# A change to a kernel

A Trainium2 kernel in raw Bass. Each change is traced through the code before it is run; then its result is given, and at the end why.

## The inputs

From the reference program:

~~~python
kernel_name = 'mk_seq_preln_d1_jaxref_r8_dae108'
_drawn_inputs = setup_inputs
def setup_inputs(seed: int=0):
    np.random.seed(seed)
    _w = jnp.asarray
    def _L0_attn_setup():
        import jax, jax.numpy as jnp
        import numpy as np
        HIDDEN = 512
        HEADS = 32
        D_K = HIDDEN // HEADS
        key = jax.random.key(seed)
        ks = jax.random.split(key, 5)
        scale = 1.0 / np.sqrt(HIDDEN)
        x = jax.random.normal(ks[0], (2, 256, HIDDEN), dtype=jnp.float32)
        w_q = jax.random.uniform(ks[1], (HIDDEN, HIDDEN), jnp.float32, -scale, scale)
        w_k = jax.random.uniform(ks[2], (HIDDEN, HIDDEN), jnp.float32, -scale, scale)
        w_v = jax.random.uniform(ks[3], (HIDDEN, HIDDEN), jnp.float32, -scale, scale)
        w_o = jax.random.uniform(ks[4], (HIDDEN, HIDDEN), jnp.float32, -scale, scale)
        return {'x': x, 'w_q': w_q, 'w_k': w_k, 'w_v': w_v, 'w_o': w_o}
    _L0_attn_in = _L0_attn_setup()
    def _L0_ffn_setup():
        import jax, jax.numpy as jnp
        import numpy as np
        H, F, E, K = (512, 800, 8, 2)
        B, S = (1, 64)
        key = jax.random.key(seed)
        k0, k1, k2, k3, k4 = jax.random.split(key, 5)
        x = jax.random.normal(k0, (B, S, H), dtype=jnp.float32)
        gate_w = jax.random.normal(k1, (E, H), dtype=jnp.float32) * 0.02
        w1 = jax.random.normal(k2, (E, F, H), dtype=jnp.float32) * 0.02
        w3 = jax.random.normal(k3, (E, F, H), dtype=jnp.float32) * 0.02
        w2 = jax.random.normal(k4, (E, H, F), dtype=jnp.float32) * 0.02
        return {'x': x, 'gate_w': gate_w, 'w1': w1, 'w2': w2, 'w3': w3}
    _L0_ffn_in = _L0_ffn_setup()
    _d = {'L0_attn_x': _L0_attn_in['x'], 'L0_attn_w_q': _L0_attn_in['w_q'], 'L0_attn_w_k': _L0_attn_in['w_k'], 'L0_attn_w_v': _L0_attn_in['w_v'], 'L0_attn_w_o': _L0_attn_in['w_o'], 'L0_ffn_gate_w': _L0_ffn_in['gate_w'], 'L0_ffn_w1': _L0_ffn_in['w1'], 'L0_ffn_w2': _L0_ffn_in['w2'], 'L0_ffn_w3': _L0_ffn_in['w3']}
    _x0 = _d['L0_attn_x']
    _d['L0_attn_x'] = jax.random.normal(jax.random.fold_in(jax.random.key(seed), 1), (2, 512, 512), dtype=_x0.dtype)
    del _x0
    return _d
def setup_inputs(seed=0):
    import zlib
    import numpy as np
    out = dict(_drawn_inputs(seed))
    spreads = {}
    factors = {'L0_attn_w_q': 5.831,
     'L0_attn_w_k': 4.907,
     'L0_attn_w_v': 3.023,
     'L0_attn_w_o': 3.0,
     'L0_ffn_gate_w': 3.956,
     'L0_ffn_w1': 3.502,
     'L0_ffn_w2': 3.421,
     'L0_ffn_w3': 3.413}
    for name, (base, spread) in spreads.items():
        noise = np.random.default_rng([zlib.crc32(name.encode()), seed]).standard_normal(out[name].shape)
        drawn = base * np.exp(spread * noise) if base else spread * noise
        out[name] = jnp.asarray(drawn.astype(out[name].dtype))
    for name, factor in factors.items():
        out[name] = (out[name] * factor).astype(out[name].dtype)
    return out
~~~

## The kernel

This version passes the check below. Parts that the changes do not touch are left out, as marked.

~~~python
import concourse.bass as bass
from concourse import mybir
from contextlib import ExitStack
P = 128
B, S, HID = 2, 512, 512
NH, D = 32, 16
T = B * S
NT = T // P
TPB = S // P
HC = HID // P
E, F, TOPK = 8, 800, 2
FC = -(-F // P)
FTAIL = F - (FC - 1) * P
STACK = 3 * FTAIL
GH = 4
NG = B * NH // GH
UNITS = 8
PROD = 3
ROWS = PROD * D
MROW = 64 + ROWS
RING = 3
ROW = 100
SUBS = 3
CAP = SUBS * ROW
MT = (T * TOPK - E) // CAP + E
LT = -(-T * TOPK // CAP)
NSUB = MT * SUBS
RANKS = 1024
UNIT = 2 * HC * P
TUNIT = 2 * HC * FTAIL
NU = FC
LOADS = ((0, 2), (2, 4), (4, NU))
W13 = (FC - 1) * UNIT + TUNIT
PARTS = 5
EPS = 1e-5
def moe_layer(nc: bass.Bass, x, wq, wk, wv, wo, gw, w13, w2, w2t, out):
    f32, f32r, bf16 = mybir.dt.float32, mybir.dt.float32r, mybir.dt.bfloat16
    i32, u32 = mybir.dt.int32, mybir.dt.uint32
    ALU, ACT, AX = mybir.AluOpType, mybir.ActivationFunctionType, mybir.AxisListType
    xn2_dram = nc.dram_tensor("xn2_rows", [T, HID], f32, kind="Internal").ap()
    ctx = ExitStack()
    with ctx:
        def sem(name):
            return ctx.enter_context(nc.semaphore(name))
        def sb(c, name, shape, dt=f32):
            return c.enter_context(nc.sbuf_tensor(name, shape, dt))
# ... lines 47 to 54 left out
        e_of = sb(ctx, "e_of", [P, NT, E])
        e_before = sb(ctx, "e_before", [P, E, E])
        tile_of = sb(ctx, "tile_of", [P, MT, E])
        sub_of = sb(ctx, "sub_of", [P, NSUB])
        full_at = sb(ctx, "full_at", [P, E, T // CAP + 1])
        row_of = sb(ctx, "row_of", [P, ROW])
        token_parts = sb(ctx, "token_parts", [P, 2, TOPK, NT])
        dump_1 = sb(ctx, "dump_1", [P, MT, SUBS])
        gw_sb = sb(ctx, "gw_sb", [P, HC, E])
        proj = ExitStack()
        q_hi = sb(proj, "q_hi", [P, NT, S], f32r)
        q_lo = sb(proj, "q_lo", [P, NT, S], f32r)
        k_hi = sb(proj, "k_hi", [P, NT, S], f32r)
        k_lo = sb(proj, "k_lo", [P, NT, S], f32r)
        o_all = q_hi[:, :, :].bitcast(f32)
        wo_sb = q_lo[:, 0:HC, :].bitcast(f32)
        w_raw = [t[:, HC:2 * HC, :].bitcast(f32) for t in (q_lo, k_lo, k_hi)]
        att = ExitStack()
        q_shape, k_shape = [P, 2, 4, S], [P, 4, S]
        q0 = sb(att, "q_stack0", q_shape, f32r)
        k0 = sb(att, "k_stack0", k_shape, f32r)
        v_ones = sb(att, "v_ones", [P, NT, NH, D, 2])
        sum_rec = sb(att, "sum_rec", [P, 2, GH * S // P])
        rec_row = sb(att, "rec_row", [P, S])
        pro = ExitStack()
        w_hi, w_lo = zip(*((sb(pro, f"w{n}_hi", [P, HC, HID], f32r), sb(pro, f"w{n}_lo", [P, HC, HID], f32r))
                           for n in "qkv"))
        pro.close()
        q1 = sb(att, "q_stack1", q_shape, f32r)
        k1 = sb(att, "k_stack1", k_shape, f32r)
        q2 = sb(att, "q_stack2", q_shape, f32r)
        k2 = sb(att, "k_stack2", k_shape, f32r)
        qs, ks = (q0, q1, q2), (k0, k1, k2)
        pro = ExitStack()
        x_sb = sb(pro, "x_sb", [P, NT, HID])
        xnT_hi = sb(pro, "xnT_hi", [P, HC, S], f32r)
        xnT_lo = sb(pro, "xnT_lo", [P, HC, S], f32r)
        pro.close()
        probs_t = sb(att, "probs_t", [P, 2, GH, S])
        o_raw = sb(att, "o_raw", [P, 2, S])
        rec_all = sb(att, "rec_all", [P, S])
        o_norm = sb(att, "o_norm", [P, 2, S])
        att.close()
        proj.close()
        w13_hi = sb(ctx, "w13_hi", [P, W13], f32r)
        w13_lo = sb(ctx, "w13_lo", [P, W13], f32r)
        w2_hi = sb(ctx, "w2_hi", [P, FC, HID], f32r)
        x1 = sb(ctx, "x1", [P, NT, HID])
        xn2 = sb(ctx, "xn2", [P, NT, HID])
        xn2T = k_lo[:, 0:4, :].bitcast(f32).rearrange("p a (c t) -> p a c t", c=HC)
        w13_sb = sb(ctx, "w13_sb", [P, W13])
# ... lines 106 to 162 left out
        ps4 = ctx.enter_context(nc.psum_tensor("ps4", [P, 4, 512], f32))
        ps2 = ctx.enter_context(nc.psum_tensor("ps2", [P, 2, 512], f32))
        ps_o = ctx.enter_context(nc.psum_tensor("ps_o", [P, 512], f32))
        ps_m = ctx.enter_context(nc.psum_tensor("ps_m", [P, 512], f32))
        banks = [ps4[:, i, :] for i in range(4)] + [ps2[:, i, :] for i in range(2)] + [ps_o[:, :], ps_m[:, :]]
        NB = len(banks)
        s_x = [sem(f"s_x{b}") for b in range(B)]
# ... lines 170 to 176 left out
        s_xn = sem("s_xn")
        s_job = sem("s_job")
        s_ja = sem("s_ja")
        s_jd = sem("s_jd")
        s_stack = [sem(f"s_stack{r}") for r in range(RING)]
        s_row = [sem(f"s_row{r}") for r in range(4)]
        s_ones = sem("s_ones")
        s_sn = sem("s_sn")
        s_mx = sem("s_mx")
        s_mt = sem("s_mt")
# ... lines 187 to 216 left out
        N_CONST = 13
        jobs = []
        for b in range(B):
            jobs += [("t", b, i) for i in range(TPB)]
            jobs += [(kind, b, i) for kind in "qk" for i in range(HC)]
            jobs += [("v", b, i) for i in range(TPB)]
        n_of = {j: n for n, j in enumerate(jobs)}
        a_count = [n + 1 for n in range(len(jobs))]
        d_count, c = [], 0
        for j in jobs:
            c += j[0] in "tqk"
            d_count.append(c)
        nj = len(jobs) // B
        bank_of = [n % NB for n in range(nj)] + [(0, 1, 2, 3, 6)[n % 5] for n in range(nj)]
        job_bank = [banks[k] for k in bank_of]
        early = [divmod(n, 4 * TPB) for n in range(8 * TPB)]
        between = [[early.pop(0) for _ in range(0 if n < TPB - 1 else 2 + n % 2) if early] for n in range(nj)]
        def job_read(eng, n):
            if jobs[n][0] in "tqk":
                eng.wait_ge(s_jd, d_count[n])
            eng.wait_ge(s_ja, a_count[n])
        def head_at(g, j):
            at = (g // 2) % RING
            return qs[at][:, j % 2, 2 * (g % 2) + j // 2, :], ks[at][:, 2 * (g % 2) + j // 2, :]
        def scores_at(u2):
            j, qt = divmod(u2, TPB)
            return j, qt, (j % 2) * 8 + (j // 2) * TPB + qt
        turns = []
        for s in range(-2, NG):
            turns += [(s + 2, u2) for u2 in range(2)]
            turns += [(s + 1, "maxima")] * (s + 1 >= 0)
            turns += [(s + 2, u2) for u2 in range(2, 4 * TPB)]
        turns = [t for t in turns if t[0] < NG]
        turns += [(t, "projection") for t in range(TPB)] + [(t, "router") for t in range(NT)]
        max_banks = [ps2[:, 0, :], ps2[:, 1, :], ps_m[:, :]]
        turn_of = {t: n for n, t in enumerate(turns)}
        def tiles_taken(eng):
            eng.wait_ge(s_slot, 1)
            return eng.value_load(more_i[0:1, 0:1], min_val=0, max_val=MT - LT) + LT
        def unit_at(u):
            return u * UNIT, UNIT if u < NU - 1 else TUNIT
        y_banks = (ps2[:, 0, :], ps2[:, 1, :], ps_o[:, :])
        def rows_bank(i, m):
            return (ps_m[:, :], ps2[:, 0, :], ps2[:, 1, :])[m] if isinstance(i, int) and i == 0 else ps_m[:, :]
        def max_bank(g, what):
            return max_banks[turn_of[g, what] % 3]
        def max_bank_free(eng, g, what):
            n = turn_of[g, what] - 3
            if n >= 0:
                before, what = turns[n]
                if what in ("maxima", "projection", "router"):
                    eng.wait_ge({"maxima": s_mr, "projection": s_res, "router": s_t2e}[what], before + 1)
                else:
                    eng.wait_ge(s_mx, before * 16 + what + 1)
        block = ctx.enter_context(nc.Block())
        @block.sync
        def _(sp):
            x_t = x.rearrange("(n p) h -> p n h", p=P)
            for half, done in ((0, s_x[0]), (1, s_x_more)):
                at = slice(half * TPB // 2, (half + 1) * TPB // 2)
                sp.dma_start(x_sb[:, at, :], x_t[:, at, :]).then_inc(done, 16)
            for to, w, done in zip(w_raw, (wq, wk, wv), s_w):
                sp.dma_start(to, w.rearrange("p (c e) -> p c e", c=HC)).then_inc(done, 16)
            sp.dma_start(x_sb[:, TPB:NT, :], x_t[:, TPB:NT, :]).then_inc(s_x[1], 16)
            sp.wait_ge(s_zero, 3)
            for m in range(SUBS):
                sp.dma_start(out[T + m * P:T + (m + 1) * P, :], rec_row[:, :]).then_inc(s_init, 16)
            def ready(pair):
                if pair != 1:
                    sp.wait_ge(s_ones, 2 * min(pair + 1, RING))
                if pair >= RING:
                    sp.wait_ge(s_st, UNITS * (2 * (pair - RING) + 2))
                sp.wait_ge(s_jd, d_count[n_of["k", pair // HC, pair % HC]])
            def stack(pair, pars, kinds):
                at = pair % RING
                for par in pars:
                    for part, (qsrc, ksrc) in enumerate(((q_hi, k_hi), (q_lo, k_hi), (q_hi, k_lo))):
                        dst = slice(64 * par + D * part, 64 * par + D * (part + 1))
                        for kind in kinds:
                            to, frm = (qs[at][dst, par, :, :], qsrc) if kind == "q" else (ks[at][dst, :, :], ksrc)
                            sp.dma_start(to.bitcast(f32),
                                         frm[64 * par:64 * par + 64, pair, :].bitcast(f32)).then_inc(s_stack[at], 16)
            for s in range(-4, NG + 2):
                g = s + 1
                if 0 <= g < NG:
                    sp.wait_ge(s_mr, g + 1)
                    for par in range(2):
                        sp.dma_start(qs[(g // 2) % RING][MROW:MROW + 1, par, 2 * (g % 2):2 * (g % 2) + 2, :].bitcast(f32)
                                     .rearrange("a p (t c) -> a (p t) c", c=P),
                                     max_rows[8 * par:8 * par + 8, g % 2, :].bitcast(f32)).then_inc(s_row[g % 4], 16)
                g = s - 2
                if 0 <= g < NG:
                    sp.wait_ge(s_rc, g + 1)
                    if g >= 1:
                        sp.wait_ge(s_sh, g)
                    sp.dma_start(rec_row[1:P:2 * D, :], sum_rec[:, g % 2, :]).then_inc(s_rb, 16)
                g = s - 1
                if 0 <= g < NG:
                    sp.wait_ge(s_or, g + 1)
                    if g >= 2:
                        sp.wait_ge(s_rb, 16 * (g - 1))
                    sp.dma_start(sum_rec[:, g % 2, :], o_raw[1:P:2 * D, g % 2, :]).then_inc(s_so[g % 2], 16)
                if s in (-4, -3) or s >= 0:
                    pair = (s + 4) // 2
                    if pair < NG // 2:
                        if s % 2 == 0:
                            ready(pair)
                        stack(pair, [s % 2], "qk")
                elif s == -2:
                    sp.wait_ge(s_ones, 3)
                    ready(1)
                    stack(1, range(2), "q")
                elif s == -1:
                    sp.wait_ge(s_ones, 4)
                    stack(1, range(2), "k")
                g = s - 2
                if g >= 0:
                    sp.wait_ge(s_on, g + 1)
                    sp.dma_start(o_all[64 * (g % 2):64 * (g % 2) + 64, g // 2, :],
                                 o_norm[0:P:2, g % 2, :]).then_inc(s_oc[g % 2], 16)
                if g == 8:
                    sp.dma_start(wo_sb, wo.rearrange("p (c e) -> p c e", c=HC)).then_inc(s_wo, 16)
                    sp.dma_start(gw_sb[:, :, :], gw.rearrange("p (c e) -> p c e", c=HC)).then_inc(s_gw, 16)
                if s in (NG - 2, NG - 1):
                    b = s - (NG - 2)
                    sp.wait_ge(s_st, UNITS * (NG - 2))
                    sp.dma_start(x1[:, b * TPB:(b + 1) * TPB, :], x_t[:, b * TPB:(b + 1) * TPB, :]).then_inc(s_x[b], 16)
            sp.wait_ge(s_pv, TPB * NG)
            sp.wait_ge(s_on, NG)
            def of_tile(i):
                return (sp.value_load(tile_i[0:1, bass.ds(i, 1)], min_val=0, max_val=E - 1),
                        sp.value_load(new_i[0:1, bass.ds(i, 1)], min_val=0, max_val=1))
            def load13(q, e, cond):
                u0, u1 = LOADS[q]
                at = slice(unit_at(u0)[0], sum(unit_at(u1 - 1)))
                sp.dma_start(w13_sb[:, at], w13[bass.ds(e, 1), :, at].rearrange("a p n -> (a p) n"),
                             cond=cond).then_inc(s_w13[q], 16)
            def load2(e, cond):
                sp.dma_start(w2_sb[:, 0:FC - 1, :].rearrange("p c f -> p (c f)"),
                             w2[bass.ds(e, 1), :, :].rearrange("a p n -> (a p) n"), cond=cond).then_inc(s_w2, 16)
                sp.dma_start(w2_sb[0:STACK, FC - 1, :],
                             w2t[bass.ds(e, 1), :, :].broadcast_to([3, FTAIL, HID]), cond=cond).then_inc(s_w2, 16)
            def ahead(i):
                e, new = of_tile(i)
                for q, (_, u1) in enumerate(LOADS):
                    sp.wait_ge(s_lo13, NU * (i - 1) + u1)
                    load13(q, e, new)
                for h in range(3):
                    sp.wait_ge(s_lo2[h], i)
                load2(e, new)
# ... lines 367 to 383 left out
            ahead(1)
            n = tiles_taken(sp)
            with sp.Fori(1, MT - 1) as i:
                with sp.If(i < n - 1):
                    ahead(i + 1)
        @block.gpsimd
        def _(pool):
            pool.memset(ident[:, :], 0.0).then_inc(s_zero, 1)
            pool.memset(before_b[:, :], 1.0).then_inc(s_zero, 1)
            pool.memset(rec_row[:, :], 0.0).then_inc(s_zero, 1)
            pool.wait_ge(s_zero, 3)
            pool.affine_select(out=ident[:, :], in_=ident[:, :], compare_op=ALU.not_equal, fill=1.0,
                               base=0, pattern=[[-1, P]], channel_multiplier=1).then_inc(s_const, 1)
            pool.affine_select(out=before_b[:, :], in_=before_b[:, :], compare_op=ALU.is_gt, fill=0.0,
                               base=0, pattern=[[1, P]], channel_multiplier=-1).then_inc(s_const, 1)
            pool.memset(ones_b[:, :], 1.0).then_inc(s_const, 1)
            pool.memset(v_ones[:, :, :, :, 1], 1.0).then_inc(s_const, 1)
            def prepare(r):
                pool.memset(qs[r][:, :, :, :].bitcast(f32), 0.0).then_inc(s_ones, 1)
                pool.memset(ks[r][:, :, :].bitcast(f32), 1.0).then_inc(s_ones, 1)
            prepare(0)
            pool.iota(e_of[:, :, :], pattern=[[0, NT], [1, E]], base=0, channel_multiplier=0,
                      allow_small_or_imprecise_dtypes=True).then_inc(s_const, 1)
            pool.iota(tile_of[:, :, :], pattern=[[1, MT], [0, E]], base=0, channel_multiplier=0,
                      allow_small_or_imprecise_dtypes=True).then_inc(s_const, 1)
            pool.iota(row_of[:, :], pattern=[[1, ROW]], base=0, channel_multiplier=0,
                      allow_small_or_imprecise_dtypes=True).then_inc(s_const, 1)
            pool.iota(sub_of[:, :], pattern=[[1, NSUB]], base=0, channel_multiplier=0,
                      allow_small_or_imprecise_dtypes=True).then_inc(s_const, 1)
            pool.iota(full_at[:, :, :], pattern=[[0, E], [CAP, T // CAP + 1]], base=0, channel_multiplier=0,
                      allow_small_or_imprecise_dtypes=True).then_inc(s_const, 1)
            pool.iota(token_parts[:, 0, :, :], pattern=[[0, TOPK], [P, NT]], base=0, channel_multiplier=0,
                      allow_small_or_imprecise_dtypes=True).then_inc(s_const, 1)
            pool.iota(token_parts[:, 1, :, :], pattern=[[0, TOPK], [0, NT]], base=1, channel_multiplier=1,
                      allow_small_or_imprecise_dtypes=True).then_inc(s_const, 1)
            pool.iota(dump_1[:, :, :], pattern=[[0, MT], [P, SUBS]], base=T + 1, channel_multiplier=1,
                      allow_small_or_imprecise_dtypes=True).then_inc(s_const, 1)
            pool.memset(e_before[:, :, :], 1.0).then_inc(s_zt, 1)
            pool.wait_ge(s_zt, 1)
            pool.affine_select(out=e_before[:, :, :], in_=e_before[:, :, :], compare_op=ALU.is_gt, fill=0.0,
                               base=0, pattern=[[1, E], [-1, E]], channel_multiplier=0).then_inc(s_const, 1)
            pool.wait_ge(s_job, n_of["q", 1, HC - 1] + 1)
            pool.memset(q1[:, :, :, :].bitcast(f32), 0.0).then_inc(s_ones, 1)
            pool.wait_ge(s_job, n_of["k", 1, HC - 1] + 1)
            pool.memset(k1[:, :, :].bitcast(f32), 1.0).then_inc(s_ones, 1)
            pool.wait_ge(s_job, len(jobs))
            prepare(2)
            for g in range(NG):
                pool.wait_ge(s_sh, g + 1)
                if g >= 2:
                    pool.wait_ge(s_oc[g % 2], 16 * (g // 2))
                pool.tensor_tensor(o_norm[:, g % 2, :], o_raw[:, g % 2, :], rec_all[:, :],
                                   ALU.mult).then_inc(s_on, 1)
            pool.wait_ge(s_pv, TPB * NG)
            pool.memset(w2_sb[:, FC - 1, :], 0.0).then_inc(s_tail, 1)
            def rows_in(i, count):
                pool.tensor_copy(from_now[0:ROW, :], from_row[0:ROW, bass.ds(SUBS * i, SUBS)]).then_inc(s_now, 1)
                pool.wait_ge(s_now, count)
                pool.tensor_tensor(carrier[:, SUBS:], dump_1[:, 0, 0:1], dump_1[:, 0, 0:1], ALU.add)
                for m in range(SUBS):
                    pool.indirect_dma_start(
                        out=xg[0:ROW, m, :], out_offset=None, in_=xn2_dram[:, :],
                        in_offset=bass.IndirectOffsetOnAxis(ap=from_now[0:ROW, m:m + 1], axis=0)).then_inc(s_xg[m], 16)
            def add_rows(i, count):
                pool.tensor_copy(to_now[0:ROW, :], to_row[0:ROW, bass.ds(SUBS * i, SUBS)]).then_inc(s_now, 1)
                pool.wait_ge(s_now, count)
                for m in range(SUBS):
                    pool.wait_ge(s_ye, SUBS * i + m + 1)
                    pool.tensor_tensor(carrier[:, m:m + 1], dump_1[:, 0, 0:1], dump_1[:, 0, 0:1], ALU.add)
                    pool.indirect_dma_start(
                        out=out[:, :], out_offset=bass.IndirectOffsetOnAxis(ap=to_now[0:ROW, m:m + 1], axis=0),
                        in_=y_sb[0:ROW, m, :], in_offset=None, compute_op=ALU.add).then_inc(s_add[m], 16)
            def added(i):
                for m in range(SUBS):
                    pool.wait_ge(s_add[m], 16 * i)
            def step(i, more=True):
                if more:
                    pool.wait_ge(s_xt, SUBS * (i + 1))
                    rows_in(i + 1, 2 * i + 2)
                if not (isinstance(i, int) and i == 0):
                    added(i)
                add_rows(i, 2 * i + (3 if more else 2))
            pool.wait_ge(s_where, 1)
            pool.wait_ge(s_rows, 16 * B)
# ... lines 468 to 478 left out
        def _(pe):
            pe.wait_ge(s_const, 1)
            def three(o, x_hi, x_lo, w_hi, w_lo, start, stop):
                pe.matmul(o, x_hi, w_hi, start=start, stop=False)
                pe.matmul(o, x_hi, w_lo, start=False, stop=False)
                return pe.matmul(o, x_lo, w_hi, start=False, stop=stop)
            def pv(g, kc):
                if not 0 <= g < NG:
                    return
                pe.wait_ge(s_ex, UNITS * g + 2 * (kc + 1))
                if kc == 0 and g >= 1:
                    pe.wait_ge(s_or, g)
                for j in range(GH):
                    last = pe.matmul(ps_o[32 * j:32 * j + 32, :],
                                     v_ones[:, (g // 8) * TPB + kc, (g % 8) * GH + j, :, :].rearrange("p d o -> p (d o)"),
                                     probs_t[:, kc % 2, j, :], start=(kc == 0), stop=(kc == TPB - 1),
                                     tile_position=(0, 32 * j))
                last.then_inc(s_pv, 1)
            def max_t(g):
                pe.wait_ge(s_mx, 16 * (g + 1))
                max_bank_free(pe, g, "maxima")
                pe.transpose(max_bank(g, "maxima")[0:4 * GH, 0:P], neg_max[:, g % 2, :], ident[:, :]).then_inc(s_mt, 1)
            def key_max(g, u2):
                if g >= NG:
                    return
                j, qt, _ = scores_at(u2)
                q, k = head_at(g, j)
                max_bank_free(pe, g, u2)
                pe.matmul(max_bank(g, u2), q[0:MROW, qt * P:(qt + 1) * P],
                          k[0:MROW, :], start=True, stop=True).then_inc(s_sn, 1)
            def scores(g, u):
                if not 0 <= g < NG:
                    return
                n = g * UNITS + u
                if n >= 2:
                    pe.wait_ge(s_ex, n - 1)
                kc, half = divmod(u, 2)
                for c in range(2):
                    q, k = head_at(g, 2 * half + c)
                    last = pe.matmul(ps4[:, 2 * (n % 2) + c, :], k[0:MROW + 1, kc * P:(kc + 1) * P],
                                     q[0:MROW + 1, :], start=True, stop=True)
                last.then_inc(s_st, 1)
            for n, (kind, b, i) in enumerate(jobs):
                before = [m for m in range(n) if bank_of[m] == bank_of[n]]
                if before:
                    job_read(pe, before[-1])
                o = job_bank[n]
                if kind == "t":
                    pe.wait_ge(s_xn, b * TPB + i + 1)
                    for c in range(HC):
                        last = pe.transpose(o[:, c * P:(c + 1) * P], x_sb[:, b * TPB + i, c * P:(c + 1) * P], ident[:, :])
                else:
                    which = "qkv".index(kind)
                    pe.wait_ge(s_wl, which + 1)
                    pe.wait_ge(s_jd, d_count[n_of[("t", b, TPB - 1)]])
                    at = slice(i * P, (i + 1) * P)
                    for c in range(HC):
                        x2 = [t[:, c, :] for t in (xnT_hi, xnT_lo)]
                        w2 = [t[which][:, c, :] for t in (w_hi, w_lo)]
                        if kind == "v":
                            last = three(o, *(t[:, at] for t in x2), *w2, c == 0, c == HC - 1)
                        else:
                            last = three(o, *(t[:, at] for t in w2), *x2, c == 0, c == HC - 1)
                last.then_inc(s_job, 1)
                if b == 1:
                    if between[n - nj] and (0, 0) == between[n - nj][0]:
                        pe.wait_ge(s_ja, a_count[nj - 1])
                        pe.wait_ge(s_jd, d_count[nj - 1])
                        pe.wait_ge(s_stack[0], 16 * 12)
                    for g, u2 in between[n - nj]:
                        if (g, u2) == (1, 2):
                            max_t(0)
                        key_max(g, u2)
            pe.wait_ge(s_const, N_CONST)
            pe.wait_ge(s_ja, a_count[-1])
            pe.wait_ge(s_jd, d_count[-1])
            def project(o, t, c0, c1):
                b, qt = divmod(t, TPB)
                for c in range(c0, c1):
                    last = pe.matmul(o, o_all[:, b * HC + c, qt * P:(qt + 1) * P], wo_sb[:, c, :],
                                     start=(c == 0), stop=(c == HC - 1))
                return last
            def packed(n):
                for r in range(2):
                    pe.wait_ge(s_oc[r], 16 * n // 2)
            def projection(t):
                pe.wait_ge(s_wo, 16)
                packed(NG // B)
                max_bank_free(pe, t, "projection")
                project(max_bank(t, "projection"), t, 0, HC).then_inc(s_op, 1)
            for s in range(0, NG + 1):
                ga = s + 2
                if ga < NG and ga % 2 == 0:
                    pe.wait_ge(s_stack[(ga // 2) % RING], 16 * 12 * (ga // 2 // RING + 1))
                if 0 <= s < NG:
                    pe.wait_ge(s_row[s % 4], 32 * (s // 4 + 1))
                for p in range(TPB):
                    key_max(ga, 4 * p)
                    key_max(ga, 4 * p + 1)
                    if p < 2:
                        pv(s - 1, p + 2)
                    else:
                        pv(s, p - 2)
                    if p == 0 and 0 <= s + 1 < NG:
# ... lines 583 to 593 left out
            for t in range(TPB, NT):
                project(ps4[:, t % TPB, :], t, 0, HC - 1)
            packed(NG)
            for t in range(TPB, NT):
                project(ps4[:, t % TPB, :], t, HC - 1, HC).then_inc(s_op, 1)
            pe.wait_ge(s_gw, 16)
            pe.wait_ge(s_or, NG)
            for b in range(B):
                tiles = range(b * TPB, (b + 1) * TPB)
                for t in tiles:
                    pe.wait_ge(s_xn2, t + 1)
                    max_bank_free(pe, t, "router")
                    o = max_bank(t, "router")
                    for c in range(HC):
                        last = pe.transpose(o[:, c * P:(c + 1) * P], xn2[:, t, c * P:(c + 1) * P], ident[:, :])
                    last.then_inc(s_t2, 1)
                for t in tiles:
                    pe.wait_ge(s_t2e, t + 1)
                    for c in range(HC):
                        last = pe.matmul(ps_o[:, t * E:(t + 1) * E], xn2T[:, t % TPB, c, :], gw_sb[:, c, :],
                                         start=(c == 0), stop=(c == HC - 1))
                    last.then_inc(s_lg, 1)
            pe.wait_ge(s_pick, 1)
            pk = picks[:, :, :].rearrange("p t e -> p (t e)")
            for d in range(1, NT):
                pe.matmul(ps_m[:, d * E:NT * E], ones_b[:, :], pk[:, 0:(NT - d) * E],
                          start=(d == 1), stop=False, skip_group_check=True)
            pe.matmul(ps_m[:, 0:NT * E], before_b[:, :], pk, start=False, stop=True, skip_group_check=True)
            for t in range(NT):
                last = pe.matmul(ps2[:, 0, 0:E], ones_b[:, :], pk[:, t * E:(t + 1) * E],
                                 start=(t == 0), stop=(t == NT - 1))
            last.then_inc(s_rank, 1)
            for k in range(TOPK):
                pe.wait_ge(s_hot, k + 1)
                for t in range(NT):
                    last = pe.matmul(ps4[0:ROW, 0, 0:PARTS * NSUB], row_hot[:, k, t, :],
                                     of_slot[:, k, t, :, :].rearrange("p a m -> p (a m)"),
                                     start=(k == 0 and t == 0), stop=(k == TOPK - 1 and t == NT - 1))
            last.then_inc(s_inv, 1)
            def rows_in(i, m):
                pe.wait_ge(s_xg[m], 16 * (i + 1))
                first = isinstance(i, int) and i == 0
                if not first:
                    pe.wait_ge(s_xl, SUBS * i + m)
                for c in range(HC):
                    last = pe.transpose(rows_bank(i, m)[:, c * ROW:(c + 1) * ROW], xg[0:ROW, m, c * P:(c + 1) * P],
                                        ident[0:ROW, 0:ROW])
                last.then_inc(s_xt, 1)
            def up(i):
                first = isinstance(i, int) and i == 0
                pe.wait_ge(s_xl, SUBS * (i + 1))
                for u in range(NU):
# ... lines 646 to 649 left out
                    wide = size // (2 * HC)
                    pair = 2 * (u % 2)
                    if u < NU - 1:
                        for half, done in ((0, s_ug), (1, s_up)):
                            if u >= 2:
                                pe.wait_ge((s_silu, s_act)[half], NU * i + u - 1)
                            for c in range(HC):
                                w = slice(at + (half * HC + c) * wide, at + (half * HC + c + 1) * wide)
                                last = three(ps4[:, pair + half, 0:CAP], w13_hi[:, w], w13_lo[:, w], xgT_hi[:, c, :],
                                             xgT_lo[:, c, :], c == 0, c == HC - 1)
                            last.then_inc(done, 1)
                    else:
                        pe.wait_ge(s_silu, NU * i + u - 1)
                        for c in range(HC):
                            w = slice(at + 2 * c * wide, at + 2 * (c + 1) * wide)
                            last = three(ps4[0:2 * wide, pair, 0:CAP], w13_hi[:, w], w13_lo[:, w], xgT_hi[:, c, :],
                                         xgT_lo[:, c, :], c == 0, c == HC - 1)
                        last.then_inc(s_up, 1)
            def down(i, m):
                first = isinstance(i, int) and i == 0
                if not first:
                    pe.wait_ge(s_ye, SUBS * (i - 1) + m + 1)
                rows = slice(m * ROW, (m + 1) * ROW)
                for c in range(FC):
                    if m == 0 and c in (0, FC // 2):
# ... lines 675 to 677 left out
                    if c < FC - 1:
                        three(y_banks[m][0:ROW, :], act_hi[:, c, rows], act_lo[:, c, rows], w2_hi[:, c, :],
                              w2_lo[:, c, :], c == 0, False)
                    else:
                        if m == 0:
                            pe.wait_ge(s_lo2[2], i + 1)
                        pe.matmul(y_banks[m][0:ROW, :], act_hi[0:STACK, c, rows], w2_hi[0:STACK, c, :],
                                  start=False, stop=True).then_inc(s_down, 1)
            def step(i, more=True):
                up(i)
                for m in range(SUBS):
                    if more:
                        rows_in(i + 1, m)
                    down(i, m)
# ... lines 692 to 700 left out
        def _(a):
            def root(n, t0):
                a.wait_ge(s_var, n)
                a.activation(rstd[:, t0:t0 + TPB], rstd[:, t0:t0 + TPB], ACT.Sqrt).then_inc(s_std, 1)
            def weights(which):
                a.wait_ge(s_w[which], 16)
                a.activation(w_hi[which][:, :, :], w_raw[which], ACT.Copy).then_inc(s_wh, 1)
            def maxima(g):
                a.wait_ge(s_mt, g + 1)
                if g >= 2:
                    a.wait_ge(s_row[(g - 2) % 4], 32 * ((g - 2) // 4 + 1))
                a.activation(max_rows[:, g % 2, :], max_bank(g, "maxima")[0:4 * GH, 0:P], ACT.Copy).then_inc(s_mr, 1)
            root(1, 0)
            weights(0)
            for n, (kind, b, i) in enumerate(jobs):
                o = job_bank[n]
                if (kind, b, i) == ("q", 0, 0):
                    weights(1)
                    weights(2)
                    root(2, TPB)
                a.wait_ge(s_job, n + 1)
                if kind == "t":
                    a.activation(xnT_hi[:, :, i * P:(i + 1) * P], o.rearrange("p (c t) -> p c t", c=HC),
                                 ACT.Copy).then_inc(s_ja, 1)
                elif kind == "v":
                    a.activation(v_ones[:, b * TPB + i, :, :, 0], o.rearrange("p (h d) -> p h d", d=D),
                                 ACT.Copy).then_inc(s_ja, 1)
                else:
                    hi = q_hi if kind == "q" else k_hi
                    a.activation(hi[:, b * HC + i, :], o, ACT.Copy).then_inc(s_ja, 1)
                if b == 1 and (1, 2) in between[n - nj]:
                    maxima(0)
            for s in range(0, NG + 1):
                for u in range(UNITS):
# ... lines 735 to 744 left out
                    if 0 <= s < NG:
                        n = s * UNITS + u
                        kc, half = divmod(u, 2)
                        m = s * TPB + kc
                        if m >= 2 and half == 0:
                            a.wait_ge(s_pv, m - 1)
                        a.wait_ge(s_st, n + 1)
                        a.activation(probs_t[:, kc % 2, 2 * half:2 * half + 2, :], ps4[:, 2 * (n % 2):2 * (n % 2) + 2, :],
                                     ACT.Exp, scale=D ** -0.5).then_inc(s_ex, 1)
            for t in range(NT):
# ... lines 755 to 763 left out
            def split13(i, u):
                first = isinstance(i, int) and i == 0
                a.wait_ge(s_w13[min(u // 2, len(LOADS) - 1)], 16 * (i + 2))
                if not first:
                    a.wait_ge(s_up, NU * (i - 1) + u + 1)
                at = slice(unit_at(u)[0], sum(unit_at(u)))
                a.activation(w13_hi[:, at], w13_sb[:, at], ACT.Copy).then_inc(s_hi13, 1)
            def split2(i, h):
                a.wait_ge(s_w2, 32 * (i + 2))
                if not (isinstance(i, int) and i == 0):
                    a.wait_ge(s_down, SUBS * i)
                c = slice(FC // 2, FC) if h else slice(0, FC // 2)
                a.activation(w2_hi[:, c, :], w2_sb[:, c, :], ACT.Copy).then_inc(s_hi2, 1)
            def silu(i, u):
# ... lines 778 to 790 left out
                else:
                    a.activation(gate[:, u % 2, :], ps4[:, 2 * (u % 2), 0:CAP], ACT.Silu).then_inc(s_silu, 1)
            def inner_hi(i, u):
                a.wait_ge(s_act, NU * i + u + 1)
                if not (isinstance(i, int) and i == 0):
                    a.wait_ge(s_down, SUBS * i)
                if u < NU - 1:
                    a.activation(act_hi[:, u, :], act[:, u % 2, :], ACT.Copy).then_inc(s_ah, 1)
                else:
                    at = slice(FTAIL, 2 * FTAIL)
                    a.activation(act_hi[0:FTAIL, u, :], act[at, u % 2, :], ACT.Copy)
                    a.activation(act_hi[at, u, :], act[at, u % 2, :], ACT.Copy).then_inc(s_ah, 1)
            def rows_hi(i, m):
                a.wait_ge(s_xt, SUBS * i + m + 1)
                if not (isinstance(i, int) and i == 0):
                    a.wait_ge(s_up, NU * i)
                a.activation(xgT_hi[:, :, m * ROW:(m + 1) * ROW],
                             rows_bank(i, m)[:, 0:HC * ROW].rearrange("p (c t) -> p c t", c=HC), ACT.Copy).then_inc(s_xh, 1)
            def y_out(i, m):
                a.wait_ge(s_down, SUBS * i + m + 1)
                if not (isinstance(i, int) and i == 0):
                    a.wait_ge(s_add[m], 16 * i)
                a.activation(y_sb[0:ROW, m, :], y_banks[m][0:ROW, :], ACT.Copy,
                             scale=inv[0:ROW, 1, bass.ds(SUBS * i + m, 1)]).then_inc(s_ye, 1)
            def step(i, more=True):
                for u in range(NU):
                    silu(i, u)
# ... lines 818 to 841 left out
        def _(v):
            chain, norms = [0], [0]
            def link(ins):
                chain[0] += 1
                ins.then_inc(s_dve, 1)
                v.wait_ge(s_dve, chain[0])
            def norm(src, dst, t0, n, done, half=None):
                for t in range(t0, t0 + n):
                    if half is not None and t == t0 + n // 2:
                        v.wait_ge(half, 16)
                    ins = v.bn_stats(stats[:, t, :], src[:, t, :])
                link(ins)
# ... lines 854 to 864 left out
            def weights(which):
                v.wait_ge(s_wh, which + 1)
                v.tensor_tensor(w_lo[which][:, :, :], w_raw[which], w_hi[which][:, :, :].bitcast(f32),
                                ALU.subtract).then_inc(s_wl, 1)
            def norm_x(b):
                v.wait_ge(s_x[b], 16)
                norm(x_sb, lambda t: x_sb[:, t, :], b * TPB, TPB, s_xn, None if b else s_x_more)
            def maximum(g, u2):
                _, _, col = scores_at(u2)
                v.wait_ge(s_sn, g * 16 + u2 + 1)
                v.tensor_reduce(neg_max[:, g % 2, col:col + 1], max_bank(g, u2), AX.X, ALU.max,
                                negate=True).then_inc(s_mx, 1)
            norm_x(0)
            weights(0)
# ... lines 879 to 896 left out
            def residual(t):
                v.wait_ge(s_x[t // TPB], 32)
                v.wait_ge(s_op, t + 1)
                o = max_bank(t, "projection") if t < TPB else ps4[:, t % TPB, :]
                v.tensor_tensor(x1[:, t, :], o, x1[:, t, :], ALU.add).then_inc(s_res, 1)
# ... lines 902 to 998 left out
            def split13(i, u):
                v.wait_ge(s_hi13, NU * i + u + 1)
                if not (isinstance(i, int) and i == 0):
                    v.wait_ge(s_up, NU * (i - 1) + u + 1)
                at = slice(unit_at(u)[0], sum(unit_at(u)))
                v.tensor_tensor(w13_lo[:, at], w13_sb[:, at], w13_hi[:, at].bitcast(f32),
                                ALU.subtract).then_inc(s_lo13, 1)
# ... lines 1006 to 1015 left out
            def split2(i, h):
                v.wait_ge(s_hi2, 2 * i + h + 1)
                if not (isinstance(i, int) and i == 0):
                    v.wait_ge(s_down, SUBS * i)
                c = slice(FC // 2, FC - 1) if h else slice(0, FC // 2)
                v.tensor_tensor(w2_lo[:, c, :], w2_sb[:, c, :], w2_hi[:, c, :].bitcast(f32),
                                ALU.subtract).then_inc(s_lo2[h], 1)
                if h:
                    at = slice(FTAIL, 2 * FTAIL)
                    v.tensor_tensor(w2_hi[at, FC - 1, :], w2_sb[at, FC - 1, :], w2_hi[at, FC - 1, :].bitcast(f32),
                                    ALU.subtract).then_inc(s_lo2[2], 1)
            def rows_lo(i, m):
                v.wait_ge(s_xh, SUBS * i + m + 1)
                if not (isinstance(i, int) and i == 0):
                    v.wait_ge(s_up, NU * i)
                at = slice(m * ROW, (m + 1) * ROW)
                v.tensor_tensor(xgT_lo[:, :, at], rows_bank(i, m)[:, 0:HC * ROW].rearrange("p (c t) -> p c t", c=HC),
                                xgT_hi[:, :, at].bitcast(f32), ALU.subtract).then_inc(s_xl, 1)
            def gated(i, u):
# ... lines 1035 to 1041 left out
                if u < NU - 1:
                    v.tensor_tensor(act[:, u % 2, :], gate[:, u % 2, :], ps4[:, pair + 1, 0:CAP], ALU.mult).then_inc(s_act, 1)
                else:
                    at = slice(FTAIL, 2 * FTAIL)
                    v.tensor_tensor(act[at, u % 2, :], gate[at, u % 2, :], ps4[at, pair, 0:CAP], ALU.mult).then_inc(s_act, 1)
            def inner_lo(i, u):
                v.wait_ge(s_ah, NU * i + u + 1)
                if not (isinstance(i, int) and i == 0):
                    v.wait_ge(s_down, SUBS * i)
                if u < NU - 1:
                    v.tensor_tensor(act_lo[:, u, :], act[:, u % 2, :], act_hi[:, u, :].bitcast(f32),
                                    ALU.subtract).then_inc(s_al, 1)
                else:
                    at = slice(FTAIL, 2 * FTAIL)
                    v.tensor_tensor(act_hi[2 * FTAIL:STACK, u, :], act[at, u % 2, :], act_hi[at, u, :].bitcast(f32),
                                    ALU.subtract).then_inc(s_al, 1)
            def step(i, more=True):
                for u in range(NU):
                    gated(i, u)
# ... lines 1061 to 1082 left out
def kernel(L0_attn_x, L0_attn_w_q, L0_attn_w_k, L0_attn_w_v, L0_attn_w_o,
# ... lines 1084 to 1087 left out
    def rows_first(w_t):
        r, n = w_t.shape
        return np.ascontiguousarray(w_t.reshape(r // P, P, n).transpose(1, 0, 2).reshape(P, -1))
# ... lines 1091 to 1113 left out
    args = [nc.dram_tensor(k, a.shape, mybir.dt.from_np(a.dtype), kind="ExternalInput").ap() for k, a in arrays.items()]
    args.append(nc.dram_tensor("out", (T + SUBS * P, HID), mybir.dt.float32, kind="ExternalOutput").ap())
# ... lines 1116 to 1119 left out
~~~

## The check

Each version is built for the chip and then run in the instruction-level simulator with its race detector on. The run must end, and the outputs must be finite and agree with the reference within bounds. A version can fail by a data race, a semaphore race, a deadlock, NaN or inf, wrong values, a read of memory that it has not written, or a refusal by the build. The simulator fills memory that was never written with NaN and refuses most reads of bytes that still belong to an earlier tile. The race detector takes semaphore waits and drains, with what follows from them, as order. Queue order serves between TensorE's matmuls and transposes, except in the row-tile case below; on another engine it does not order a compute instruction's write after an earlier compute instruction's read, whatever the distance. It also counts as data races, when nothing orders them, two engines on one PSUM bank and 32-partition quadrant, reads included; two matmuls from different row tiles of one tiling mode into one bank and quadrant; and two Pool instructions in which different Q7 cores both read or both write the same 16 partitions, the cores being counted from each operand's start partition. A wait on an engine's compute instruction covers its earlier compute instructions. Most reads of SBUF or PSUM bytes last written under another tensor's name are refused, padding included.

## Change 1, to the kernel above

~~~diff
--- before.py
+++ after.py
@@ -17,7 +17,7 @@
 UNITS = 8
 PROD = 3
 ROWS = PROD * D
-MROW = 64 + ROWS
+HALF = 64
 RING = 3
 ROW = 100
 SUBS = 3
@@ -70,7 +70,7 @@
         wo_sb = q_lo[:, 0:HC, :].bitcast(f32)
         w_raw = [t[:, HC:2 * HC, :].bitcast(f32) for t in (q_lo, k_lo, k_hi)]
         att = ExitStack()
-        q_shape, k_shape = [P, 2, 4, S], [P, 4, S]
+        q_shape, k_shape = [P, 4, S], [P, 4, S]
         q0 = sb(att, "q_stack0", q_shape, f32r)
         k0 = sb(att, "k_stack0", k_shape, f32r)
         v_ones = sb(att, "v_ones", [P, NT, NH, D, 2])
@@ -235,12 +235,13 @@
             if jobs[n][0] in "tqk":
                 eng.wait_ge(s_jd, d_count[n])
             eng.wait_ge(s_ja, a_count[n])
-        def head_at(g, j):
-            at = (g // 2) % RING
-            return qs[at][:, j % 2, 2 * (g % 2) + j // 2, :], ks[at][:, 2 * (g % 2) + j // 2, :]
+        def head_at(g, j, rows):
+            at, slot, row = (g // 2) % RING, 2 * (g % 2) + j // 2, HALF * (j % 2)
+            return [t[at][row:row + rows, slot, :] for t in (qs, ks)]
         def scores_at(u2):
-            j, qt = divmod(u2, TPB)
-            return j, qt, (j % 2) * 8 + (j // 2) * TPB + qt
+            pair, par = divmod(u2, 2)
+            slot, qt = divmod(pair, TPB)
+            return 2 * slot + par, qt, par * 2 * TPB + slot * TPB + qt
         turns = []
         for s in range(-2, NG):
             turns += [(s + 2, u2) for u2 in range(2)]
@@ -283,7 +284,7 @@
                 sp.dma_start(out[T + m * P:T + (m + 1) * P, :], rec_row[:, :]).then_inc(s_init, 16)
             def ready(pair):
                 if pair != 1:
-                    sp.wait_ge(s_ones, 2 * min(pair + 1, RING))
+                    sp.wait_ge(s_ones, min(pair + 1, RING))
                 if pair >= RING:
                     sp.wait_ge(s_st, UNITS * (2 * (pair - RING) + 2))
                 sp.wait_ge(s_jd, d_count[n_of["k", pair // HC, pair % HC]])
@@ -291,17 +292,18 @@
                 at = pair % RING
                 for par in pars:
                     for part, (qsrc, ksrc) in enumerate(((q_hi, k_hi), (q_lo, k_hi), (q_hi, k_lo))):
-                        dst = slice(64 * par + D * part, 64 * par + D * (part + 1))
+                        dst = slice(HALF * par + D * part, HALF * par + D * (part + 1))
                         for kind in kinds:
-                            to, frm = (qs[at][dst, par, :, :], qsrc) if kind == "q" else (ks[at][dst, :, :], ksrc)
-                            sp.dma_start(to.bitcast(f32),
-                                         frm[64 * par:64 * par + 64, pair, :].bitcast(f32)).then_inc(s_stack[at], 16)
+                            to, frm = (qs, qsrc) if kind == "q" else (ks, ksrc)
+                            sp.dma_start(to[at][dst, :, :].bitcast(f32),
+                                         frm[HALF * par:HALF * (par + 1), pair, :].bitcast(f32)).then_inc(s_stack[at], 16)
             for s in range(-4, NG + 2):
                 g = s + 1
                 if 0 <= g < NG:
                     sp.wait_ge(s_mr, g + 1)
                     for par in range(2):
-                        sp.dma_start(qs[(g // 2) % RING][MROW:MROW + 1, par, 2 * (g % 2):2 * (g % 2) + 2, :].bitcast(f32)
+                        row = HALF * par + ROWS
+                        sp.dma_start(qs[(g // 2) % RING][row:row + 1, 2 * (g % 2):2 * (g % 2) + 2, :].bitcast(f32)
                                      .rearrange("a p (t c) -> a (p t) c", c=P),
                                      max_rows[8 * par:8 * par + 8, g % 2, :].bitcast(f32)).then_inc(s_row[g % 4], 16)
                 g = s - 2
@@ -323,11 +325,10 @@
                             ready(pair)
                         stack(pair, [s % 2], "qk")
                 elif s == -2:
-                    sp.wait_ge(s_ones, 3)
+                    sp.wait_ge(s_ones, 2)
                     ready(1)
                     stack(1, range(2), "q")
                 elif s == -1:
-                    sp.wait_ge(s_ones, 4)
                     stack(1, range(2), "k")
                 g = s - 2
                 if g >= 0:
@@ -399,7 +400,6 @@
             pool.memset(ones_b[:, :], 1.0).then_inc(s_const, 1)
             pool.memset(v_ones[:, :, :, :, 1], 1.0).then_inc(s_const, 1)
             def prepare(r):
-                pool.memset(qs[r][:, :, :, :].bitcast(f32), 0.0).then_inc(s_ones, 1)
                 pool.memset(ks[r][:, :, :].bitcast(f32), 1.0).then_inc(s_ones, 1)
             prepare(0)
             pool.iota(e_of[:, :, :], pattern=[[0, NT], [1, E]], base=0, channel_multiplier=0,
@@ -423,9 +423,7 @@
             pool.affine_select(out=e_before[:, :, :], in_=e_before[:, :, :], compare_op=ALU.is_gt, fill=0.0,
                                base=0, pattern=[[1, E], [-1, E]], channel_multiplier=0).then_inc(s_const, 1)
             pool.wait_ge(s_job, n_of["q", 1, HC - 1] + 1)
-            pool.memset(q1[:, :, :, :].bitcast(f32), 0.0).then_inc(s_ones, 1)
-            pool.wait_ge(s_job, n_of["k", 1, HC - 1] + 1)
-            pool.memset(k1[:, :, :].bitcast(f32), 1.0).then_inc(s_ones, 1)
+            prepare(1)
             pool.wait_ge(s_job, len(jobs))
             prepare(2)
             for g in range(NG):
@@ -502,10 +500,9 @@
                 if g >= NG:
                     return
                 j, qt, _ = scores_at(u2)
-                q, k = head_at(g, j)
+                q, k = head_at(g, j, ROWS)
                 max_bank_free(pe, g, u2)
-                pe.matmul(max_bank(g, u2), q[0:MROW, qt * P:(qt + 1) * P],
-                          k[0:MROW, :], start=True, stop=True).then_inc(s_sn, 1)
+                pe.matmul(max_bank(g, u2), q[:, qt * P:(qt + 1) * P], k, start=True, stop=True).then_inc(s_sn, 1)
             def scores(g, u):
                 if not 0 <= g < NG:
                     return
@@ -514,9 +511,8 @@
                     pe.wait_ge(s_ex, n - 1)
                 kc, half = divmod(u, 2)
                 for c in range(2):
-                    q, k = head_at(g, 2 * half + c)
-                    last = pe.matmul(ps4[:, 2 * (n % 2) + c, :], k[0:MROW + 1, kc * P:(kc + 1) * P],
-                                     q[0:MROW + 1, :], start=True, stop=True)
+                    q, k = head_at(g, 2 * half + c, ROWS + 1)
+                    last = pe.matmul(ps4[:, 2 * (n % 2) + c, :], k[:, kc * P:(kc + 1) * P], q, start=True, stop=True)
                 last.then_inc(s_st, 1)
             for n, (kind, b, i) in enumerate(jobs):
                 before = [m for m in range(n) if bank_of[m] == bank_of[n]]
~~~

### Trace

1. The diff in order.
 - `MROW` goes and `HALF = 64` comes in.
 - `q_shape` goes from [P,2,4,S] to [P,4,S].
 - `head_at` takes a row count and returns that many rows of the q and k stacks, from the start of a 64-row half.
 - `scores_at` alternates par fastest.
 - `ready` counts one `s_ones` per pair.
 - `stack` writes q without the par index.
 - The row DMA targets row 48 or 112.
 - At s == -2 the wait is `s_ones` 2, and at s == -1 the wait is gone.
 - `prepare` drops the q memset, and `prepare(1)` replaces the separate q1 and k1 memsets.
 - `key_max` reads 48 rows and `scores` reads 49 (banks ps2, ps_m, ps4).

2. Index maps. With TPB = 4, u2 = 0 gives pair 0, par 0, so j = 0, qt = 0, col = 0. u2 = 1 gives j = 1, col 8. u2 = 7 gives pair 3, par 1, so j = 1, qt = 3, col 11. u2 = 15 gives pair 7, slot 1, qt 3, so j = 3, col 15. All 16 columns are hit once. The row DMA takes `max_rows[8 * par:8 * par + 8]` and spreads it as slot*4+qt, which is the same order. The map holds.

3. Are unwritten q rows read now that the zero memset is gone? `stack` writes 16 rows for each of three parts: 0:48 for par 0 and 64:112 for par 1. `key_max` reads exactly `row:row + ROWS`. `scores` adds row 48 or 112, which the max-row DMA writes in q behind `s_row` and the 1.0 memset fills in k. Rows 49:63 are not read, so nothing is missing.

4. Row tiles. Par 0 starts at partition 0 and par 1 at 64, with 48 or 49 rows each, and the Trainium skill's TensorE page allows start partitions 0/32/64/96. In `scores`, c = 0 goes to ps4 bank 0 or 2 and c = 1 to bank 1 or 3, so a given bank always sees one row tile. In `key_max`, consecutive turns use different entries of `max_banks`. Reuse three turns later does change row tile, but `max_bank_free` waits on `s_mx` for the reduce that read that bank, and that reduce waited on `s_sn`. No two row tiles meet in one bank.

5. Semaphore counts. `s_ones` now totals 3. `ready(0)` wants 1, pair 2 wants 3 and pair 3 wants min(4,3) = 3. At s == -2 the wait is 2, met by `prepare(1)` after `s_job` passes ("q",1,3). There is no cycle here, since that `s_job` value does not depend on the q1 stack.

6. Buffer addresses change, because the q stacks sit below buffers whose lifetimes were matched by nested stacks. Counted in KiB per partition from the point after `rec_row`: the first `pro` holds six weight tensors of 4*512*4 = 8 each.
 - wq_hi 0-8, wq_lo 8-16, wk_hi 16-24, wk_lo 24-32, wv_hi 32-40, wv_lo 40-48.
 - Then `pro.close()`.
 - Before the change, q1 16 + k1 8 + q2 16 + k2 8 = 48, exactly the weights' extent, so x_sb began at 48.
 - After it, q1 0-8, k1 8-16, q2 16-24, k2 24-32, and `x_sb` (8*512*4 = 16) takes 32-48.

 So x_sb tiles 0-3 lie on wv_hi and tiles 4-7 on wv_lo.

7. Do the lifetimes keep these apart? First wv_hi against tiles 0-3. ACT calls `weights(2)` at job ("q",0,0), after waiting `s_job` for all four "t" jobs of b = 0. The transposes that read tiles 0-3 are complete, and their `s_xn` wait covers the loads and norms. That half is ordered.

8. Now wv_lo against tiles 4-7. SP loads `x_sb[:, TPB:NT, :]` early, with `s_x[1]`. That value is waited in `norm_x(1)`, whose result PE transposes in the "t" jobs of b = 1. DVE `weights(2)` writes wv_lo after `s_wh` 3, a chain that contains `s_w[2]` and `s_job` 4 but not `s_x[1]`. PE's "v" jobs of b = 0 wait for `s_wl` 3 and come before the "t" jobs of b = 1 on the same queue. So wv_lo must be written before those transposes and stay intact through the "v" jobs of b = 1, while x_sb 4-7 must hold the input until the transposes. Both cannot hold.

9. How does the collision show? The order of `norm_x(1)` against `weights(2)` on DVE is in lines 879 to 896, left out.
 - If `weights(2)` comes first, the SP DMA write of tiles 4-7 and the DVE write of wv_lo touch the same 8 KiB with no printed wait between them. The wv load finished earlier on the same queue, but the Trainium skill's DMA page says DMAs through one queue are not ordered, so `s_w[2]` proves nothing about `s_x[1]`. The norm's writes to x_sb also have no printed wait against the b = 0 "v" reads of wv_lo.
 - If `norm_x(1)` comes first, `s_x[1]` orders the load. The transposes then read x_sb bytes last written as wv_lo.

 ACT's order, weights 1 and 2 and then `root(2, TPB)`, suggests the first arrangement.

10. Other moved buffers. q1 lies on wq_hi and k1 on wq_lo; q1 is filled after `s_ones` 2 and k1 from `prepare(1)` on, hence both after the last q job. q2 and k2 lie on wk_hi and wk_lo and follow `s_job` = len(jobs). x1 starts 65,536 bytes into the `proj` region (25,600*2 + 14,336), now on q0 and k0. Its DMA waits `s_st` 112, so scores through g = 13, the last users of pair 6, are done. xn2 covers v_ones tiles 0-3, which only batch 0 reads. These close.

11. Weighing: the row-tiling logic is sound, but halving the q stacks puts x_sb on wv_hi and wv_lo while both are live. The failure is certain on any schedule. The first report is expected to be the unordered writes by the x load and the wv_lo subtract; a refused read is the alternative if the unseen DVE order puts the norm first. The forecast is a data race.

Verdict before the run: it fails with a data race (chance of passing: 3 in 100).

### Result

The version read memory that it had not written, or went out of bounds.

~~~text
RuntimeError: Attempt to read data for sbuf tensor x_sb (id: 42) accessed memory that's potentially conflicting with
  - wv_lo (line 46, 
~~~

## Trying a fix

Steps 6 to 9 found this fault; of the two outcomes in step 11, the run shows the refused read. `x_sb` (id: 42) meets bytes of `wv_lo` (line 46, where the message is cut): `x_sb` began at 32 KiB, inside the weights' 48 KiB.

~~~diff
--- before.py
+++ after.py
@@ -80,4 +80,7 @@
         w_hi, w_lo = zip(*((sb(pro, f"w{n}_hi", [P, HC, HID], f32r), sb(pro, f"w{n}_lo", [P, HC, HID], f32r))
                            for n in "qkv"))
+        x_sb = sb(pro, "x_sb", [P, NT, HID])
+        xnT_hi = sb(pro, "xnT_hi", [P, HC, S], f32r)
+        xnT_lo = sb(pro, "xnT_lo", [P, HC, S], f32r)
         pro.close()
         q1 = sb(att, "q_stack1", q_shape, f32r)
@@ -86,9 +89,4 @@
         k2 = sb(att, "k_stack2", k_shape, f32r)
         qs, ks = (q0, q1, q2), (k0, k1, k2)
-        pro = ExitStack()
-        x_sb = sb(pro, "x_sb", [P, NT, HID])
-        xnT_hi = sb(pro, "xnT_hi", [P, HC, S], f32r)
-        xnT_lo = sb(pro, "xnT_lo", [P, HC, S], f32r)
-        pro.close()
         probs_t = sb(att, "probs_t", [P, 2, GH, S])
         o_raw = sb(att, "o_raw", [P, 2, S])
~~~

Weights, `x_sb`, `xnT_hi` and `xnT_lo` now share one stack: 0-48, 48-64, 64-72 and 72-80 KiB, so none overlap. The total is below the original's. `probs_t` stays at 32-48, on wv_hi and wv_lo, and `o_raw` now lies on `x_sb`; both are first written after every job has finished. The later buffers in the left-out lines lie over shifted attention buffers, and an early write among them is the main risk, with a hidden second fault behind it. Chance of passing: 83 in 100.

The patched version passed the check.

The pass confirms that moving `x_sb`, `xnT_hi` and `xnT_lo` past the weights cures the fault by giving both tenants their own bytes; the patched version was not run on a chip. No wait was added and the halved stacks stay. `probs_t` now shares bytes with `wv_hi` and `wv_lo`, so it rests on the job waits. The forecast's risk in left-out lines did not show in this run.

## Why change 1 failed

The rule, a refused read of bytes last written under another name, is the checker's; the overlap comes from the code. Before the change the q and k stacks allocated after the weights, 16+8+16+8 KiB, filled exactly the weights' extent, and nothing else kept the input off it. A chip would be harmed too (not run): input and weights need the same bytes at once, since the "v" jobs of batch 1 still read `wv_lo`.

The trace in hindsight. Steps 6 to 8 reached the cause. Step 11 ranked the symptoms wrongly, resting on the first case of step 9: "If `weights(2)` comes first, the SP DMA write of tiles 4-7 and the DVE write of wv_lo touch the same 8 KiB". That overlap is real, but step 9 did not follow the bytes from the subtract to the next read under the name `x_sb`. In that arrangement too, `norm_x(1)` reads `x_sb` through `ins = v.bn_stats(stats[:, t, :], src[:, t, :])`. The load is issued early with no wait, so if it landed before the subtract, those bytes are last written as `wv_lo` and the read is refused.

Step 9 named a read of such bytes only when the norm comes first, and step 11 made the refused read the alternative. Once the load has landed before the subtract, the arrangement with `weights(2)` first gives a refused read, beside the race between the load and the subtract. That race stays possible in the failing version, though its run did not report it. The patched version separates the buffers, so it has neither.

To carry over. When a change resizes or moves a buffer in a stack of reused allocations, add up the offsets of everything allocated after it against the earlier tenants still live. Then follow each shared byte past the conflicting writes to its next read, which can be what the checker refuses first.
